# A change to a kernel

A Trainium2 kernel in Tile. Each change is traced through the code before it is run; then its result is given, and at the end why.

## The inputs

From the reference program:

~~~python
kernel_name = 'mk_adj_seq_d2_adj_512_4fa527'
~~~

The reference program's inputs, by name, type and shape:

~~~text
x: float32 [2708, 512]
adj: int32 [2708, 2708]
L0_gnn_Wq: float32 [512, 512]
L0_gnn_bq: float32 [512]
L0_gnn_Wk: float32 [512, 512]
L0_gnn_bk: float32 [512]
L0_gnn_Wv: float32 [512, 512]
L0_gnn_bv: float32 [512]
L0_gnn_Wo: float32 [512, 512]
L0_gnn_bo: float32 [512]
L0_gnn_W1: float32 [2048, 512]
L0_gnn_b1: float32 [2048]
L0_gnn_W2: float32 [512, 2048]
L0_gnn_b2: float32 [512]
L0_gnn_ln1_g: float32 [512]
L0_gnn_ln1_b: float32 [512]
L0_gnn_ln2_g: float32 [512]
L0_gnn_ln2_b: float32 [512]
L1_gnn_Wq: float32 [512, 512]
L1_gnn_bq: float32 [512]
L1_gnn_Wk: float32 [512, 512]
L1_gnn_bk: float32 [512]
L1_gnn_Wv: float32 [512, 512]
L1_gnn_bv: float32 [512]
L1_gnn_Wo: float32 [512, 512]
L1_gnn_bo: float32 [512]
L1_gnn_W1: float32 [2048, 512]
L1_gnn_b1: float32 [2048]
L1_gnn_W2: float32 [512, 2048]
L1_gnn_b2: float32 [512]
L1_gnn_ln1_g: float32 [512]
L1_gnn_ln1_b: float32 [512]
L1_gnn_ln2_g: float32 [512]
L1_gnn_ln2_b: float32 [512]
~~~

## The kernel

This version passes the check below. Parts that the changes do not touch are left out, as marked.

~~~python
from contextlib import ExitStack
import concourse.bass as bass
import concourse.tile as tile
from concourse import mybir
from concourse.masks import make_identity
from concourse._compat import with_exitstack
F32 = mybir.dt.float32
I32 = mybir.dt.int32
U16 = mybir.dt.uint16
BF16 = mybir.dt.bfloat16
AF = mybir.ActivationFunctionType
ALU = mybir.AluOpType
AX = mybir.AxisListType
PSUM = bass.MemoryType.PSUM
DRAM = bass.MemoryType.DRAM
P = 128
DM = 512
NH = 8
DK = DM // NH
FF = 2048
NC = DM // P
NP = NH // 2
NFC = FF // P
TB = 512
KB = 512
EPS = 1e-5
NEG = -1.0e9
LOWEST = -3.0e38
SAFE = 60.0
LIST = 24
SEG = 247
CAPS = (22, 14, 13, 12, 12, 11, 11, 10, 10, 9, 9, 9, 9, 8, 8, 8, 7, 7, 7, 6, 5, 3)
# ... lines 33 to 42 stand in the diff
    N = x.shape[0]
    NT = (N + P - 1) // P
    NKB = (N + KB - 1) // KB
    blocks = [(b, min(TB, N - b)) for b in range(0, N, TB)]
    const = ctx.enter_context(tc.tile_pool(name="const", bufs=1))
    big = ctx.enter_context(tc.tile_pool(name="big", bufs=1))
    dram = ctx.enter_context(tc.tile_pool(name="dram", bufs=1, space=DRAM))
    ident = const.tile([P, P], F32, name="ident")
    make_identity(nc, ident)
    mhalf = const.tile([P, 1], F32, name="mhalf")
    nc.gpsimd.memset(mhalf, -0.5)
    qT_d = dram.tile([DM, N], F32, name="qT_d")
    cT_d = dram.tile([DM, N], F32, name="cT_d")
    x1_d = dram.tile([N, DM], F32, name="x1_d")
    x1T_d = dram.tile([DM, N], F32, name="x1T_d")
    def chunked(ap):
        return ap.rearrange("(c p) n -> p c n", p=P)
    def spread(pool, vec, name):
        t = pool.tile([P, DM], F32, name=name)
        nc.sync.dma_start(out=t, in_=vec.to_broadcast([P, DM]))
        return t
    def project(w, srcT):
        kT = big.tile([P, NP, N], F32, tag="kT", name="kT")
        v = big.tile([P, NT, DM], F32, tag="v", name="v")
        with tc.tile_pool(name="pw", bufs=1) as pw, tc.tile_pool(
            name="px", bufs=3
        ) as px, tc.tile_pool(name="pp", bufs=4, space=PSUM) as pp:
            xs = {}
            def load(i):
                b, bw = blocks[i]
                xs[i] = px.tile([P, NC, TB], F32, tag="xg", name="xg")
                nc.sync.dma_start(out=xs[i][:, :, :bw], in_=chunked(srcT)[:, :, b : b + bw])
# ... lines 75 to 79 left out
            bk = pw.tile([P, NC], F32, name="bk")
            nc.sync.dma_start(out=bk, in_=w["bk"])
            bq = pw.tile([P, NC], F32, name="bq")
# ... lines 83 to 89 left out
                    ps = pp.tile([P, TB], F32, tag="ps", name="ps")
# ... lines 91 to 101 left out
                qs = px.tile([P, NC, TB], F32, tag="qs", name="qs", bufs=2)
                for m in range(NC):
                    ps = pp.tile([P, TB], F32, tag="ps", name="ps")
# ... lines 105 to 118 left out
                    ps = pp.tile([P, TB], F32, tag="ps", name="ps")
# ... lines 120 to 129 left out
    def attend(kT, v):
        with tc.tile_pool(name="aq", bufs=2) as aq, tc.tile_pool(
            name="am", bufs=2
        ) as am, tc.tile_pool(name="asc", bufs=4) as asc, tc.tile_pool(
            name="apt", bufs=6
        ) as apt, tc.tile_pool(name="asm", bufs=4) as asm, tc.tile_pool(
            name="ps_s", bufs=2, space=PSUM
        ) as ps_s, tc.tile_pool(name="ps_t", bufs=2, space=PSUM) as ps_t, tc.tile_pool(
# ... lines 138 to 144 left out
                aj = am.tile([P, N], I32, tag="aj", name="aj", bufs=1)
# ... lines 146 to 148 left out
                dg = asm.tile([P, P], F32, tag="dg", name="dg", bufs=1)
# ... lines 150 to 163 left out
                    ps = ps_s.tile([P, 2, KB], F32, tag="ps", name="ps")
# ... lines 165 to 252 left out
            def finish(t, j, s, rb, ct):
                weigh(t, j, s, rb, ct)
                if j == NP - 1:
                    q0, r = t * P, min(P, N - t * P)
                    nc.gpsimd.dma_start(out=chunked(cT_d)[:, :, q0 : q0 + r], in_=ct[:, :, :r])
# ... lines 258 to 269 left out
    def feed_forward(w, src, dst, dstT):
        w1 = big.tile([P, NC, FF], F32, tag="kT", name="w1")
        w2 = big.tile([P, NFC, DM], F32, tag="v", name="w2")
        with tc.tile_pool(name="fw", bufs=1) as fw, tc.tile_pool(
            name="fx", bufs=2
        ) as fx, tc.tile_pool(name="fh", bufs=NFC) as fh, tc.tile_pool(
            name="fs", bufs=4
        ) as fs, tc.tile_pool(name="ps_o", bufs=2, space=PSUM) as ps_o, tc.tile_pool(
            name="ps_t", bufs=2, space=PSUM
        ) as ps_t, tc.tile_pool(name="ps_f", bufs=3, space=PSUM) as ps_f:
# ... lines 280 to 287 left out
            def load(i):
                b, bw = blocks[i]
                cg = fx.tile([P, NC, TB], F32, tag="cg", name="cg")
                nc.sync.dma_start(out=cg[:, :, :bw], in_=chunked(cT_d)[:, :, b : b + bw])
                xs = []
                for t0 in range(0, bw, P):
                    r = min(P, bw - t0)
                    xt = fs.tile([P, DM], F32, tag="xt", name="xt", bufs=6)
                    nc.sync.dma_start(out=xt[:r], in_=src[b + t0 : b + t0 + r, :])
                    nc.gpsimd.tensor_tensor(xt[:r], xt[:r], bo[:r], ALU.add)
                    xs.append(xt)
                inputs[i] = (cg, xs)
# ... lines 300 to 397 left out
            hs = after_attention(0)
            hT = turn(0, hs)
            for i in range(len(blocks)):
# ... lines 401 to 405 left out
                if more:
                    hT = turn(i + 1, hs_next)
                finish(i, hs, fts)
                if more:
                    hs = hs_next
    for n, w in enumerate(layers):
        last = n == len(layers) - 1
        kT, v = project(w, xT if n == 0 else x1T_d)
        attend(kT, v)
        feed_forward(w, x if n == 0 else x1_d, out if last else x1_d, None if last else x1T_d)
@with_exitstack
def by_edges(ctx: ExitStack, tc: tile.TileContext, x, xT, adj, layers, out, good):
    nc = tc.nc
    N = x.shape[0]
    NT = (N + P - 1) // P
    LW = N - (NT - 1) * P
    NL = len(layers)
    assert len(CAPS) == NT and max(CAPS) < LIST
    by_hand = (mybir.EngineType.PE, mybir.EngineType.Activation, mybir.EngineType.SP)
    ctx.enter_context(tc.manual_schedule(engines=set(by_hand)))
    const = ctx.enter_context(tc.tile_pool(name="const", bufs=1))
    dram = ctx.enter_context(tc.tile_pool(name="dram", bufs=1, space=DRAM))
# ... lines 428 to 436 stand in the diff
    nc.gpsimd.memset(ones, 1.0)
    mhalf = const.tile([P, 1], F32, name="mhalf")
    nc.gpsimd.memset(mhalf, -0.5)
    idx = const.tile([P, NT, LIST], I32, name="idx")
    minus = const.tile([P, NT, LIST], F32, name="minus")
    ident_i = const.tile([P, NT], I32, name="ident_i")
    flags = const.tile([P, 4 + NL], F32, name="flags")
    nc.vector.memset(flags, 1.0)
    kv_d = [dram.tile([N, 2 * DM], F32, name=f"kv_d{n}") for n in range(NL)]
    q_d = [dram.tile([N, DM], F32, name=f"q_d{n}") for n in range(NL)]
    q_own = dram.tile([N, DM], F32, name="q_own")
    zT_d = [None] + [dram.tile([NT, P, NC, P], F32, name=f"zT_d{n}") for n in range(1, NL)]
    xb_d = [None] + [dram.tile([N, DM], F32, name=f"xb_d{n}") for n in range(1, NL)]
    rec_d = dram.tile([N, 32], F32, name="rec_d")
    def chunked(ap):
        return ap.rearrange("(c p) n -> p c n", p=P)
    def matrix(w, name, tag):
        src = chunked(w[name])
        t = wts.tile([P, src.shape[1], src.shape[2]], F32, tag=tag, name=tag)
        k = max(1, src.shape[1] // 4)
        for c in range(0, src.shape[1], k):
            nc.sync.dma_start(out=t[:, c : c + k, :], in_=src[:, c : c + k, :])
        return t
    def row(w, name, tag=None):
        t = rows.tile([P, DM], F32, tag=tag or name, name=name)
        nc.sync.dma_start(out=t, in_=w[name].to_broadcast([P, DM]))
        return t
    def given_column(w, name):
        t = small.tile([P, NC], F32, tag=name, name=name, bufs=1)
        nc.sync.dma_start(out=t, in_=w[name])
# ... lines 467 to 739 stand in the diff
        nc.sync.dma_start(out=q_own[g * P : g * P + r, :], in_=xr[:r])
    def checked():
        longer = small.tile([P, NT], F32, tag="longer", name="longer", bufs=1)
        for g in range(NT):
            nc.gpsimd.tensor_copy(longer[:, g : g + 1], minus[:, g, CAPS[g] : CAPS[g] + 1])
        most = small.tile([P, 1], F32, tag="most", name="most", bufs=1)
        nc.vector.tensor_reduce(most, longer, AX.X, ALU.max)
        nc.vector.tensor_scalar(flags[:, 1:2], most, 0.0, None, ALU.is_lt)
        least = small.tile([P, 2], F32, tag="least", name="least", bufs=1)
        nc.vector.memset(least, 0.0)
        nc.vector.tensor_reduce(least[:, 0:1], minus[:, : NT - 1, 0], AX.X, ALU.min)
        nc.vector.tensor_copy(least[:LW, 1:2], minus[:LW, NT - 1, 0:1])
        nc.vector.tensor_scalar(flags[:, 2:4], least, 0.0, None, ALU.is_equal)
    def fetch(n, to, table, g):
        r = size(g)
        if n == 0:
            gather(to[:r], table, ident_i[:r, g : g + 1])
        else:
            nc.sync.dma_start(out=to[:r], in_=table[g * P : g * P + r, :])
    def gather(to, table, s):
        nc.gpsimd.indirect_dma_start(
            out=to,
            out_offset=None,
            in_=table[:, :],
            in_offset=bass.IndirectOffsetOnAxis(ap=s, axis=0),
            bounds_check=N - 1,
            oob_is_err=False,
        )
    def asked(n, g):
        r = size(g)
        q = at.tile([P, DM], F32, tag="q", name="q", bufs=2)
        if n == 0 and g not in blocks[0] + blocks[1]:
            gather(q[:r], q_d[0], ident_i[:r, g : g + 1])
        else:
# ... lines 774 to 780 stand in the diff
        chunks = [(a, b - a) for a, b in zip(cuts, cuts[1:])]
        sc = at.tile([P, LIST, NH], F32, tag="sc", name="sc", bufs=2)
        p = at.tile([P, LIST, NH], F32, tag="p", name="p", bufs=2)
        acc = at.tile([P, SLOTS, DM], F32, tag="acc", name="acc", bufs=2)
        def load(s0, c):
            kv = at.tile([P, SLOTS, 2 * DM], F32, tag="kv", name="kv", bufs=KVB)
            for s in range(s0, s0 + c):
                gather(kv[:r, s - s0, :], kv_d[n], idx[:r, g, s : s + 1])
            return kv
        def weights(kv, s0, c):
            nc.vector.tensor_tensor(
                kv[:r, :c, :DM],
                kv[:r, :c, :DM],
                q[:r].unsqueeze(1).to_broadcast([r, c, DM]),
                ALU.mult,
            )
            nc.vector.tensor_reduce(
                sc[:r, s0 : s0 + c, :],
                kv[:r, :c, :DM].rearrange("p s (h d) -> p s h d", d=DK),
                AX.X,
                ALU.add,
            )
        def weigh(kv, s0, c):
# ... lines 804 to 808 left out
            for i in range(1, c):
                for h in range(NH):
                    hd = slice(h * DK, (h + 1) * DK)
                    nc.scalar.activation(
# ... lines 813 to 815 left out
                        scale=p[:r, s0 + i, h : h + 1],
# ... lines 817 to 828 left out
        before = None
# ... lines 830 to 859 left out
        got[g] = cx
# ... lines 861 to 885 left out
    class Layer:
        def __init__(self, n, w):
            self.n, self.w, self.w1, self.w2 = n, w, [], []
        def load_first(self):
            w = self.w
            self.wo = matrix(w, "Wo", "wo")
            self.bv = column(w, "bv")
            if self.n == 0:
                self.bo = row(w, "bo")
            self.g1 = row(w, "ln1_g")
            self.nb2 = column(w, "b2")
            nc.vector.tensor_scalar(self.nb2, self.nb2, -1.0, None, ALU.mult)
            self.b1 = small.tile([P, NFC], F32, tag="b1", name="b1", bufs=1)
            nc.sync.dma_start(out=self.b1, in_=w["b1"])
        def load_w1(self, j):
            t = wts.tile([P, NC, 2 * P], F32, tag=f"w1_{j}", name="w1")
            nc.sync.dma_start(
                out=t, in_=chunked(self.w["W1"])[:, :, 2 * P * j : 2 * P * (j + 1)]
            )
            self.w1.append(t)
        def load_w2(self, j):
            t = wts.tile([P, 2, DM], F32, tag=f"w2_{j}", name="w2")
            nc.sync.dma_start(out=t, in_=chunked(self.w["W2"])[:, 2 * j : 2 * j + 2, :])
            self.w2.append(t)
        def load_second(self, temp):
            w = self.w
            def sum_of(one, tag, other):
                t, u = row(w, one, tag), temp()
                nc.sync.dma_start(out=u, in_=other.to_broadcast([P, DM]))
                nc.vector.tensor_tensor(t, t, u, ALU.add)
                return t
            self.e1b2 = sum_of("ln1_b", "e1b2", w["b2"])
            self.g2 = row(w, "ln2_g")
            if self.n == NL - 1:
                self.e2 = row(w, "ln2_b", "e2")
            else:
                self.e2 = sum_of("ln2_b", "e2", layers[self.n + 1]["bo"])
# ... lines 923 to 929 left out
        def queries(self, block, pool=None):
            n = self.n
            if pool is not None:
                both = at.tile([P, SLOTS, 2 * DM], F32, tag="kv", name="zTs", bufs=KVB)
# ... lines 934 to 939 left out
                    zT = dn.tile([P, NC, P], F32, tag="zT", name="zT", bufs=1)
# ... lines 941 to 947 left out
        def query(self, g, zT):
            n, r = self.n, size(g)
            q = project(lambda c: zT[:, c, :r], r, self.wq, "q")
            qs = dn.tile([P, DM], F32, tag="row", name="qs", bufs=3)
            nc.vector.scalar_tensor_tensor(
                qs[:r], q[:r], DK**-0.5, self.bq[:r], ALU.mult, ALU.add
            )
            nc.sync.dma_start(out=q_d[n][g * P : g * P + r, :], in_=qs[:r])
        def attended(self, block, got):
            hs = []
            for g in block:
                r = size(g)
                cx = got.pop(g)
                xb = dn.tile([P, DM], F32, tag="row", name="xb", bufs=3)
                fetch(self.n, xb, x if self.n == 0 else xb_d[self.n], g)
                cT = dn.tile([P, NC, P], F32, tag="cT", name="cT", bufs=2)
                flip(cx, r, cT[:, :, :r], self.bv)
                o = project(lambda c: cT[:, c, :r], r, self.wo, "o")
                h = dn.tile([P, DM], F32, tag="h", name="h", bufs=4)
                nc.vector.tensor_tensor(h[:r], o[:r], xb[:r], ALU.add)
                if self.n == 0:
                    nc.vector.tensor_tensor(h[:r], h[:r], self.bo[:r], ALU.add)
                norm(h, r, self.g1, self.e1b2)
                hs.append(h)
            return hs
# ... lines 973 to 980 left out
        def feed_forward(self, block, hs, hT):
# ... lines 982 to 1015 left out
            for g, a, h in zip(block, accs, hs):
# ... lines 1017 to 1020 left out
                if self.n == NL - 1:
                    nc.gpsimd.indirect_dma_start(
                        out=out,
                        out_offset=bass.IndirectOffsetOnAxis(ap=ident_i[:r, g : g + 1], axis=0),
                        in_=z[:r],
                        in_offset=None,
                        bounds_check=N - 1,
                        oob_is_err=False,
# ... lines 1029 to 1031 left out
        def keys_values(self, block, zs):
            n = self.n + 1
            kvs = at.tile([P, SLOTS, 2 * DM], F32, tag="kv", name="kvs", bufs=KVB)
            for i, (g, z) in enumerate(zip(block, zs)):
                r = size(g)
                zT = dn.tile([P, NC, P], F32, tag="cT", name="zT", bufs=2)
                if r < P:
                    nc.gpsimd.memset(zT, 0.0)
                flip(z, r, zT[:, :, :r], self.nbo)
                kv = kvs[:, i, :]
                k = project(lambda c: zT[:, c, :r], r, self.kv[0], "k")
                nc.vector.tensor_tensor(kv[:r, :DM], k[:r], self.bk[:r], ALU.add)
                v = project(lambda c: zT[:, c, :r], r, self.kv[1], "v")
                nc.scalar.copy(kv[:r, DM:], v[:r])
                nc.gpsimd.indirect_dma_start(
                    out=kv_d[n][:, :],
                    out_offset=bass.IndirectOffsetOnAxis(ap=ident_i[:r, g : g + 1], axis=0),
                    in_=kv[:r],
                    in_offset=None,
                    bounds_check=N - 1,
                    oob_is_err=False,
# ... lines 1053 to 1098 stand in the diff
            more = k + 1 < NB
            asking = iter(())
# ... lines 1101 to 1107 stand in the diff
                if f in (0, 3, 6, 9):
                    next(asking, None)
# ... lines 1110 to 1117 stand in the diff
                    nxt.load_w1(f // 2)
                    if f > 2:
                        nxt.load_w2(f // 2 - 1)
                if f == 5 and behind:
                    now.keys_values(*behind)
# ... lines 1123 to 1154 stand in the diff
    nc.tensor.matmul(pr[:1, :1], ones[:, :1], held, start=True, stop=True)
    nc.vector.tensor_copy(good, pr[:1, :1])
def gnn_transformer(tc: tile.TileContext, x, xT, adj, layers, out):
    nc = tc.nc
    with tc.tile_pool(name="result", bufs=1) as result:
        good = result.tile([1, 1], F32, name="good")
        by_edges(tc, x, xT, adj, layers, out, good)
        redo = result.tile([1, 1], I32, name="redo")
        nc.vector.tensor_scalar(redo, good, P - 0.5, None, ALU.is_lt)
        again = nc.values_load(redo[0:1, 0:1], min_val=0, max_val=1)
        with tc.If(again > 0):
            by_rows(tc, x, xT, adj, layers, out)
_MATRICES = ("Wq", "Wk", "Wv", "Wo", "W1", "W2")
_COLUMNS = ("bq", "bk", "b1")
_ROWS = ("bv", "bo", "b2", "ln1_g", "ln1_b", "ln2_g", "ln2_b")
def kernel(**inputs):
# ... lines 1171 to 1173 left out
    from concourse import mybir as _mybir
    from concourse.bass_utils import run_bass_kernel_spmd as _run
# ... lines 1176 to 1180 left out
        return nc.dram_tensor(name, a.shape, _mybir.dt.from_np(a.dtype), kind="ExternalInput").ap()
    x = _np.asarray(inputs["x"])
    xa, xTa = given("in_x", x), given("in_xT", x.T)
    adj = given("in_adj", _np.asarray(inputs["adj"]))
# ... lines 1185 to 1199 left out
~~~

## The check

Each version is built for the chip and then run in the instruction-level simulator with its race detector on. The run must end, and the outputs must be finite and agree with the reference within bounds. A version can fail by a data race, a semaphore race, a deadlock, NaN or inf, wrong values, a read of memory that it has not written, or a refusal by the build. The simulator fills memory that was never written with NaN and refuses most reads of bytes that still belong to an earlier tile. Tile gives a tile its slot at its first write; tiles of one tag take their slots in the order in which the code first writes them, while other ready work may be reordered; a deadlock over slots is found when the kernel is built.

## Change 1, to the kernel above

~~~diff
--- before.py
+++ after.py
@@ -33,10 +33,11 @@
 SLOTS = 2
 KVB = 5
 CXB = 3
-AHEAD = 4
-LEAD = 1.5
-RANKED = 15
-OWN = 18
+AHEAD = 7
+XB = 256
+LEAD = 2
+RANKED = 13
+OWN = 17
 @with_exitstack
 def by_rows(ctx: ExitStack, tc: tile.TileContext, x, xT, adj, layers, out):
     nc = tc.nc
@@ -428,9 +429,11 @@
     wts = ctx.enter_context(tc.tile_pool(name="wts", bufs=1))
     rows = ctx.enter_context(tc.tile_pool(name="rows", bufs=1))
     small = ctx.enter_context(tc.tile_pool(name="small", bufs=4))
+    dn = ctx.enter_context(tc.tile_pool(name="dn", bufs=2))
     ps_a = ctx.enter_context(tc.tile_pool(name="ps_a", bufs=1, space=PSUM))
     ps_f = ctx.enter_context(tc.tile_pool(name="ps_f", bufs=2, space=PSUM))
     ps = ctx.enter_context(tc.tile_pool(name="ps", bufs=4, space=PSUM))
+    at = None
     ident = const.tile([P, P], F32, name="ident")
     make_identity(nc, ident)
     ones = const.tile([P, P], F32, name="ones")
@@ -467,273 +470,292 @@
         return t
     def turned_row(col, name, scale):
         t = rows.tile([P, DM], F32, tag=name, name=name)
+        dg = dn.tile([P, NC, P], F32, tag="row", name="dg", bufs=3)
+        for c in range(NC):
+            nc.vector.tensor_scalar(
+                dg[:, c, :], ident, col[:, c : c + 1], scale, ALU.mult, ALU.mult
+            )
+        yield t
         pr = ps.tile([P, DM], F32, tag="g", name="pr")
         for c in range(NC):
-            dg = small.tile([P, P], F32, tag="dg", name="dg", bufs=1)
-            nc.vector.tensor_scalar(dg, ident, col[:, c : c + 1], scale, ALU.mult, ALU.mult)
-            nc.tensor.matmul(pr[:, c * P : (c + 1) * P], ones, dg, start=True, stop=True)
+            nc.tensor.matmul(pr[:, c * P : (c + 1) * P], ones, dg[:, c, :], start=True, stop=True)
         nc.vector.tensor_copy(t, pr)
-        return t
     def project(xs, r, wm, name):
         o = ps.tile([P, DM], F32, tag="g", name=name)
         for c in range(NC):
             nc.tensor.matmul(o[:r], xs(c), wm[:, c, :], start=(c == 0), stop=(c == NC - 1))
         return o
+    def finish(steps):
+        for _ in steps:
+            pass
     def column(w, name):
         t = small.tile([P, NC], F32, tag=name, name=name, bufs=1)
         nc.sync.dma_start(out=t, in_=w[name].rearrange("o (c p) -> p (o c)", p=P))
         return t
     def size(g):
         return min(P, N - g * P)
-    def first(w, meanwhile):
-        with tc.tile_pool(name="pa", bufs=2) as pa:
-            codes = [pa.tile([P, N], F32, tag=f"code{i}", name="code", bufs=1) for i in range(2)]
-            def halves(code, kind, i):
-                return code.bitcast(kind).rearrange("p (n two) -> p n two", two=2)[:, :, i]
-            for code in codes:
-                nc.gpsimd.iota(
-                    halves(code, U16, 0),
-                    [[1, N]],
-                    base=1,
-                    channel_multiplier=0,
-                    allow_small_or_imprecise_dtypes=True,
-                )
-            diag = pa.tile([P, P], I32, tag="diag", name="diag", bufs=1)
-            nc.gpsimd.tensor_copy(diag, ident)
-            parts = [(m, min(SEG, N - m)) for m in range(0, N, SEG)]
-            eighth = pa.tile([P, NT, len(parts)], F32, tag="eighth", name="eighth", bufs=1)
-            nc.gpsimd.memset(eighth[:, NT - 1, :], 0.0)
-            top = pa.tile([P, NT, LIST], F32, tag="top", name="top", bufs=1)
-            nc.gpsimd.memset(top[:, NT - 1, :], 0.0)
-            rec = pa.tile([P, NT, 32], F32, tag="rec", name="rec", bufs=1)
-            nc.gpsimd.memset(rec, 0.0)
+    def lists_of(pa):
+        codes = [pa.tile([P, N], F32, tag=f"code{i}", name="code", bufs=1) for i in range(2)]
+        def halves(code, kind, i):
+            return code.bitcast(kind).rearrange("p (n two) -> p n two", two=2)[:, :, i]
+        for code in codes:
             nc.gpsimd.iota(
-                rec[:, :, LIST : LIST + 1],
-                [[P, NT], [1, 1]],
-                base=0,
-                channel_multiplier=1,
-                allow_small_or_imprecise_dtypes=True,
-            )
-            by = pa.tile([P, LIST], F32, tag="by", name="by", bufs=1)
-            nc.gpsimd.iota(
-                by,
-                [[-1, LIST]],
-                base=LIST,
+                halves(code, U16, 0),
+                [[1, N]],
+                base=1,
                 channel_multiplier=0,
                 allow_small_or_imprecise_dtypes=True,
             )
-            tri = pa.tile([P, P], F32, tag="tri", name="tri", bufs=1)
-            nc.gpsimd.affine_select(
-                tri,
-                ones,
-                [[1, P]],
-                ALU.is_gt,
-                0.0,
-                base=0,
-                channel_multiplier=-1,
-            )
-            new = pa.tile([P, NT, 32], F32, tag="new", name="new", bufs=1)
-            nc.gpsimd.memset(new, 0.0)
-            nc.gpsimd.dma_start(
-                out=rec_d[: (NT - 1) * P, :].rearrange("(g p) c -> p g c", p=P),
-                in_=new[:, : NT - 1, :],
-            )
-            nc.gpsimd.dma_start(out=rec_d[(NT - 1) * P :, :], in_=new[:LW, NT - 1, :])
-            def lists(t):
-                q0, r = t * P, size(t)
-                aj = pa.tile([P, N], I32, tag="aj", name="aj")
-                nc.sync.dma_start(out=aj[:r], in_=adj[q0 : q0 + r, :])
-                nc.gpsimd.tensor_tensor(
-                    aj[:r, q0 : q0 + r], aj[:r, q0 : q0 + r], diag[:r, :r], ALU.add
+        diag = pa.tile([P, P], I32, tag="diag", name="diag", bufs=1)
+        nc.gpsimd.tensor_copy(diag, ident)
+        parts = [(m, min(SEG, N - m)) for m in range(0, N, SEG)]
+        eighth = pa.tile([P, NT, len(parts)], F32, tag="eighth", name="eighth", bufs=1)
+        nc.gpsimd.memset(eighth[:, NT - 1, :], 0.0)
+        top = pa.tile([P, NT, LIST], F32, tag="top", name="top", bufs=1)
+        nc.gpsimd.memset(top[:, NT - 1, :], 0.0)
+        rec = pa.tile([P, NT, 32], F32, tag="rec", name="rec", bufs=1)
+        nc.gpsimd.memset(rec, 0.0)
+        nc.gpsimd.iota(
+            rec[:, :, LIST : LIST + 1],
+            [[P, NT], [1, 1]],
+            base=0,
+            channel_multiplier=1,
+            allow_small_or_imprecise_dtypes=True,
+        )
+        by = pa.tile([P, LIST], F32, tag="by", name="by", bufs=1)
+        nc.gpsimd.iota(
+            by,
+            [[-1, LIST]],
+            base=LIST,
+            channel_multiplier=0,
+            allow_small_or_imprecise_dtypes=True,
+        )
+        tri = pa.tile([P, P], F32, tag="tri", name="tri", bufs=1)
+        nc.gpsimd.affine_select(
+            tri,
+            ones,
+            [[1, P]],
+            ALU.is_gt,
+            0.0,
+            base=0,
+            channel_multiplier=-1,
+        )
+        new = pa.tile([P, NT, 32], F32, tag="new", name="new", bufs=1)
+        nc.gpsimd.memset(new, 0.0)
+        nc.gpsimd.dma_start(
+            out=rec_d[: (NT - 1) * P, :].rearrange("(g p) c -> p g c", p=P),
+            in_=new[:, : NT - 1, :],
+        )
+        nc.gpsimd.dma_start(out=rec_d[(NT - 1) * P :, :], in_=new[:LW, NT - 1, :])
+        def lists(t):
+            q0, r = t * P, size(t)
+            aj = pa.tile([P, N], I32, tag="aj", name="aj")
+            nc.sync.dma_start(out=aj[:r], in_=adj[q0 : q0 + r, :])
+            nc.gpsimd.tensor_tensor(
+                aj[:r, q0 : q0 + r], aj[:r, q0 : q0 + r], diag[:r, :r], ALU.add
+            )
+            code = codes[t % 2]
+            nc.scalar.activation(halves(code, BF16, 1)[:r], aj[:r], AF.Square)
+            tops = pa.tile([P, len(parts), 8], F32, tag="tops", name="tops")
+            for k, (m, mw) in enumerate(parts):
+                nc.vector.max(out=tops[:r, k, :], in_=code[:r, m : m + mw])
+            nc.gpsimd.tensor_copy(eighth[:r, t, :], tops[:r, :, 7])
+            left = tops.rearrange("p k e -> p (k e)")
+            for k in range(0, LIST, 8):
+                nc.vector.max(out=top[:r, t, k : k + 8], in_=left[:r])
+                if k + 8 < LIST:
+                    cb = pa.tile([P, len(parts) * 8], F32, tag="cb", name="cb")
+                    nc.vector.match_replace(
+                        out=cb[:r],
+                        in_to_replace=top[:r, t, k : k + 8],
+                        in_values=left[:r],
+                        imm_value=0.0,
+                    )
+                    left = cb
+        def ranked():
+            big = lambda name: pa.tile([P, NT, LIST], F32, tag=name, name=name, bufs=1)
+            has = big("has")
+            nc.vector.tensor_scalar(has, top, 0.5, None, ALU.is_gt)
+            low = top.bitcast(U16).rearrange("p t (e two) -> p t e two", two=2)[:, :, :, 0]
+            count = pa.tile([P, NT], F32, tag="count", name="count", bufs=1)
+            nc.vector.tensor_reduce(count, has, AX.X, ALU.add)
+            hot = big("hot")
+            nc.vector.tensor_tensor(
+                hot,
+                count.unsqueeze(2).to_broadcast([P, NT, LIST]),
+                by.unsqueeze(1).to_broadcast([P, NT, LIST]),
+                ALU.is_equal,
+            )
+            before = big("before")
+            half = NT // 2
+            halved = lambda big: big.rearrange("p (h t) e -> p h t e", h=2)
+            b2, h2 = halved(before), halved(hot)
+            nc.vector.memset(b2[:, :, 0, :], 0.0)
+            for t in range(1, half):
+                nc.vector.tensor_tensor(
+                    b2[:, :, t, :], b2[:, :, t - 1, :], h2[:, :, t - 1, :], ALU.add
                 )
-                code = codes[t % 2]
-                nc.scalar.activation(halves(code, BF16, 1)[:r], aj[:r], AF.Square)
-                tops = pa.tile([P, len(parts), 8], F32, tag="tops", name="tops")
-                for k, (m, mw) in enumerate(parts):
-                    nc.vector.max(out=tops[:r, k, :], in_=code[:r, m : m + mw])
-                nc.gpsimd.tensor_copy(eighth[:r, t, :], tops[:r, :, 7])
-                left = tops.rearrange("p k e -> p (k e)")
-                for k in range(0, LIST, 8):
-                    nc.vector.max(out=top[:r, t, k : k + 8], in_=left[:r])
-                    if k + 8 < LIST:
-                        cb = pa.tile([P, len(parts) * 8], F32, tag="cb", name="cb")
-                        nc.vector.match_replace(
-                            out=cb[:r],
-                            in_to_replace=top[:r, t, k : k + 8],
-                            in_values=left[:r],
-                            imm_value=0.0,
-                        )
-                        left = cb
-            def ranked():
-                big = lambda name: pa.tile([P, NT, LIST], F32, tag=name, name=name, bufs=1)
-                has = big("has")
-                nc.vector.tensor_scalar(has, top, 0.5, None, ALU.is_gt)
-                low = top.bitcast(U16).rearrange("p t (e two) -> p t e two", two=2)[:, :, :, 0]
-                count = pa.tile([P, NT], F32, tag="count", name="count", bufs=1)
-                nc.vector.tensor_reduce(count, has, AX.X, ALU.add)
-                hot = big("hot")
+            a2 = pa.tile([P, 2, LIST], F32, tag="sum0", name="sum0", bufs=1)
+            nc.vector.tensor_tensor(a2, b2[:, :, half - 1, :], h2[:, :, half - 1, :], ALU.add)
+            nc.vector.tensor_tensor(
+                b2[:, 1, :, :],
+                b2[:, 1, :, :],
+                a2[:, 0, :].unsqueeze(1).to_broadcast([P, half, LIST]),
+                ALU.add,
+            )
+            a = pa.tile([P, LIST], F32, tag="sum1", name="sum1", bufs=1)
+            nc.vector.tensor_tensor(a, a2[:, 0, :], a2[:, 1, :], ALU.add)
+            run = pa.tile([P, LIST], F32, tag="run0", name="run0", bufs=1)
+            nc.vector.memset(run[:, 0:1], 0.0)
+            nc.vector.tensor_copy(run[:, 1:], a[:, : LIST - 1])
+            step, k = 1, 1
+            while step < LIST:
+                nxt = pa.tile([P, LIST], F32, tag=f"run{k}", name=f"run{k}", bufs=1)
+                nc.vector.tensor_copy(nxt[:, :step], run[:, :step])
                 nc.vector.tensor_tensor(
-                    hot,
-                    count.unsqueeze(2).to_broadcast([P, NT, LIST]),
-                    by.unsqueeze(1).to_broadcast([P, NT, LIST]),
-                    ALU.is_equal,
+                    nxt[:, step:], run[:, step:], run[:, : LIST - step], ALU.add
                 )
-                before = big("before")
-                half = NT // 2
-                halved = lambda big: big.rearrange("p (h t) e -> p h t e", h=2)
-                b2, h2 = halved(before), halved(hot)
-                nc.vector.memset(b2[:, :, 0, :], 0.0)
-                for t in range(1, half):
-                    nc.vector.tensor_tensor(
-                        b2[:, :, t, :], b2[:, :, t - 1, :], h2[:, :, t - 1, :], ALU.add
+                run, step, k = nxt, 2 * step, k + 1
+            nc.vector.tensor_tensor(
+                before, before, run.unsqueeze(1).to_broadcast([P, NT, LIST]), ALU.add
+            )
+            at = pa.tile([P, NT], F32, tag="at", name="at", bufs=1)
+            for h in range(2):
+                ts = slice(h * half, (h + 1) * half)
+                pr = ps.tile([P, DM], F32, tag="g", name="pr")
+                w = half * LIST
+                nc.tensor.matmul(
+                    pr[:, :w],
+                    tri,
+                    hot[:, ts, :].rearrange("p t e -> p (t e)"),
+                    start=True,
+                    stop=False,
+                )
+                nc.tensor.matmul(
+                    pr[:, :w],
+                    ones,
+                    before[:, ts, :].rearrange("p t e -> p (t e)"),
+                    start=False,
+                    stop=True,
+                )
+                nc.vector.tensor_tensor(
+                    hot[:, ts, :].rearrange("p t e -> p (t e)"),
+                    hot[:, ts, :].rearrange("p t e -> p (t e)"),
+                    pr[:, :w],
+                    ALU.mult,
+                )
+                nc.vector.tensor_reduce(at[:, ts], hot[:, ts, :], AX.X, ALU.add)
+            ranks = pa.tile([P, NT], I32, tag="ranks", name="ranks", bufs=1)
+            nc.vector.tensor_copy(ranks, at)
+            nc.vector.tensor_tensor(rec[:, :, :LIST], has, low, ALU.mult)
+            moved = []
+            for t in range(NT):
+                r = size(t)
+                move = nc.gpsimd.indirect_dma_start(
+                    out=rec_d[:, :],
+                    out_offset=bass.IndirectOffsetOnAxis(ap=ranks[:r, t : t + 1], axis=0),
+                    in_=rec[:r, t, :],
+                    in_offset=None,
+                    bounds_check=N - 1,
+                    oob_is_err=False,
+                )
+                tc.declare_no_dep(move.ins, group="moved", reason="no two tokens have one rank")
+                tc.add_to_no_dep_group("moved", move.ins)
+                moved.append(move)
+            back = nc.sync.dma_start(
+                out=new[:, : NT - 1, :],
+                in_=rec_d[: (NT - 1) * P, :].rearrange("(g p) c -> p g c", p=P),
+            )
+            rest = nc.sync.dma_start(out=new[:LW, NT - 1, :], in_=rec_d[(NT - 1) * P :, :])
+            for load in (back, rest):
+                for move in moved:
+                    tc.add_manual_dep(
+                        load.ins,
+                        move.ins.name,
+                        mybir.DependencyInfo(
+                            mybir.DependencyClass.Sync, mybir.DependencyReason.DATA
+                        ),
+                        reason="every list is in its place",
                     )
-                a2 = pa.tile([P, 2, LIST], F32, tag="sum0", name="sum0", bufs=1)
-                nc.vector.tensor_tensor(a2, b2[:, :, half - 1, :], h2[:, :, half - 1, :], ALU.add)
-                nc.vector.tensor_tensor(
-                    b2[:, 1, :, :],
-                    b2[:, 1, :, :],
-                    a2[:, 0, :].unsqueeze(1).to_broadcast([P, half, LIST]),
-                    ALU.add,
-                )
-                a = pa.tile([P, LIST], F32, tag="sum1", name="sum1", bufs=1)
-                nc.vector.tensor_tensor(a, a2[:, 0, :], a2[:, 1, :], ALU.add)
-                run = pa.tile([P, LIST], F32, tag="run0", name="run0", bufs=1)
-                nc.vector.memset(run[:, 0:1], 0.0)
-                nc.vector.tensor_copy(run[:, 1:], a[:, : LIST - 1])
-                step, k = 1, 1
-                while step < LIST:
-                    nxt = pa.tile([P, LIST], F32, tag=f"run{k}", name=f"run{k}", bufs=1)
-                    nc.vector.tensor_copy(nxt[:, :step], run[:, :step])
-                    nc.vector.tensor_tensor(
-                        nxt[:, step:], run[:, step:], run[:, : LIST - step], ALU.add
-                    )
-                    run, step, k = nxt, 2 * step, k + 1
-                nc.vector.tensor_tensor(
-                    before, before, run.unsqueeze(1).to_broadcast([P, NT, LIST]), ALU.add
-                )
-                at = pa.tile([P, NT], F32, tag="at", name="at", bufs=1)
-                for h in range(2):
-                    ts = slice(h * half, (h + 1) * half)
-                    pr = ps.tile([P, DM], F32, tag="g", name="pr")
-                    w = half * LIST
-                    nc.tensor.matmul(
-                        pr[:, :w],
-                        tri,
-                        hot[:, ts, :].rearrange("p t e -> p (t e)"),
-                        start=True,
-                        stop=False,
-                    )
-                    nc.tensor.matmul(
-                        pr[:, :w],
-                        ones,
-                        before[:, ts, :].rearrange("p t e -> p (t e)"),
-                        start=False,
-                        stop=True,
-                    )
-                    nc.vector.tensor_tensor(
-                        hot[:, ts, :].rearrange("p t e -> p (t e)"),
-                        hot[:, ts, :].rearrange("p t e -> p (t e)"),
-                        pr[:, :w],
-                        ALU.mult,
-                    )
-                    nc.vector.tensor_reduce(at[:, ts], hot[:, ts, :], AX.X, ALU.add)
-                ranks = pa.tile([P, NT], I32, tag="ranks", name="ranks", bufs=1)
-                nc.vector.tensor_copy(ranks, at)
-                nc.vector.tensor_tensor(rec[:, :, :LIST], has, low, ALU.mult)
-                moved = []
-                for t in range(NT):
-                    r = size(t)
-                    move = nc.gpsimd.indirect_dma_start(
-                        out=rec_d[:, :],
-                        out_offset=bass.IndirectOffsetOnAxis(ap=ranks[:r, t : t + 1], axis=0),
-                        in_=rec[:r, t, :],
-                        in_offset=None,
-                        bounds_check=N - 1,
-                        oob_is_err=False,
-                    )
-                    tc.declare_no_dep(move.ins, group="moved", reason="no two tokens have one rank")
-                    tc.add_to_no_dep_group("moved", move.ins)
-                    moved.append(move)
-                back = nc.sync.dma_start(
-                    out=new[:, : NT - 1, :],
-                    in_=rec_d[: (NT - 1) * P, :].rearrange("(g p) c -> p g c", p=P),
-                )
-                rest = nc.sync.dma_start(out=new[:LW, NT - 1, :], in_=rec_d[(NT - 1) * P :, :])
-                for load in (back, rest):
-                    for move in moved:
-                        tc.add_manual_dep(
-                            load.ins,
-                            move.ins.name,
-                            mybir.DependencyInfo(
-                                mybir.DependencyClass.Sync, mybir.DependencyReason.DATA
-                            ),
-                            reason="every list is in its place",
-                        )
-                nc.vector.tensor_copy(ident_i, new[:, :, LIST])
-                nc.vector.tensor_scalar(
-                    idx, new[:, :, :LIST], 1.0, 1.0, ALU.max, ALU.subtract
-                )
-                nc.vector.tensor_scalar(
-                    minus, new[:, :, :LIST], 0.0, NEG, ALU.is_equal, ALU.mult
-                )
-                most = pa.tile([P, 1], F32, tag="most", name="most", bufs=1)
-                nc.vector.tensor_reduce(most, eighth, AX.XY, ALU.max)
-                nc.vector.tensor_scalar(flags[:, 0:1], most, 0.5, None, ALU.is_le)
-            xg = {}
-            def load(i):
-                b, bw = i * TB, min(TB, N - i * TB)
-                xg[i] = pa.tile([P, NC, TB], F32, tag="xg", name="xg")
+            nc.gpsimd.tensor_copy(ident_i, new[:, :, LIST])
+            nc.gpsimd.tensor_scalar(idx, new[:, :, :LIST], 1.0, 1.0, ALU.max, ALU.subtract)
+            nc.gpsimd.tensor_scalar(
+                minus, new[:, :, :LIST], 0.0, NEG, ALU.is_equal, ALU.mult
+            )
+            most = pa.tile([P, 1], F32, tag="most", name="most", bufs=1)
+            nc.vector.tensor_reduce(most, eighth, AX.XY, ALU.max)
+            nc.vector.tensor_scalar(flags[:, 0:1], most, 0.5, None, ALU.is_le)
+        return lists, ranked
+    def first(w, meanwhile):
+        nonlocal at
+        made, xg = [], {}
+        def load(i):
+            b, bw = i * XB, min(XB, N - i * XB)
+            if bw > 0:
+                xg[i] = wts.tile([P, NC, XB], F32, tag=f"w1_{5 + i % 3}", name="xg")
                 nc.sync.dma_start(out=xg[i][:, :, :bw], in_=chunked(xT)[:, :, b : b + bw])
-            def tokens(t):
-                i, c0 = t * P // TB, t * P % TB
-                return lambda c: xg[i][:, c, c0 : c0 + size(t)]
-            cols = given_column(w, "bq"), given_column(w, "bk")
-            load(0)
-            wk = matrix(w, "Wk", "wk")
-            bq = turned_row(cols[0], "bq", DK**-0.5)
-            bk = turned_row(cols[1], "bk", 1.0)
-            wv = matrix(w, "Wv", "wv")
-            lists(0)
-            wq = matrix(w, "Wq", "wq")
-            done, made = 1, []
-            def written():
-                t, kv, qs = made.pop(0)
-                r = size(t)
-                nc.scalar.dma_start(out=kv_d[0][t * P : t * P + r, :], in_=kv[:r])
-                nc.scalar.dma_start(out=q_d[0][t * P : t * P + r, :], in_=qs[:r])
-            for t in range(NT):
-                if t % (TB // P) == 1 and (t + 3) * P < N:
-                    load(t * P // TB + 1)
-                while done < min(NT, 1 + LEAD * (t + 1)):
+        def written():
+            t, kv, qs = made.pop(0)
+            r = size(t)
+            nc.scalar.dma_start(out=kv_d[0][t * P : t * P + r, :], in_=kv[:r])
+            nc.scalar.dma_start(out=q_d[0][t * P : t * P + r, :], in_=qs[:r])
+        cols = given_column(w, "bq"), given_column(w, "bk")
+        load(0)
+        wk = matrix(w, "Wk", "wk")
+        turning = turned_row(cols[1], "bk", 1.0)
+        bk = next(turning)
+        finish(turning)
+        turning = turned_row(cols[0], "bq", DK**-0.5)
+        bq = next(turning)
+        wv = matrix(w, "Wv", "wv")
+        wq = None
+        def tokens(t, beside):
+            i, c0 = t * P // XB, t * P % XB
+            if c0 == 0 and t > 0:
+                load(i + 1)
+            r = size(t)
+            xs = lambda c: xg[i][:, c, c0 : c0 + r]
+            kv = wts.tile([P, 2 * DM], F32, tag=f"w2_{5 + t % 3}", name="kvs")
+            k = project(xs, r, wk, "k")
+            nc.vector.tensor_tensor(kv[:r, :DM], k[:r], bk[:r], ALU.add)
+            v = project(xs, r, wv, "v")
+            nc.scalar.copy(kv[:r, DM:], v[:r])
+            beside()
+            q = project(xs, r, wq, "q")
+            qs = dn.tile([P, DM], F32, tag="row", name="qs", bufs=3)
+            nc.vector.scalar_tensor_tensor(qs[:r], q[:r], DK**-0.5, bq[:r], ALU.mult, ALU.add)
+            made.append((t, kv, qs))
+        with tc.tile_pool(name="pa", bufs=2) as pa:
+            lists, ranked = lists_of(pa)
+            done = 0
+            def beside():
+                nonlocal done, wq
+                if t == 0:
+                    wq = matrix(w, "Wq", "wq")
+                while done < min(NT, 1 + LEAD * t):
                     lists(done)
                     done += 1
-                if t == RANKED:
-                    ranked()
-                r = size(t)
-                xs = tokens(t)
-                kv = pa.tile([P, 2 * DM], F32, tag="kvs", name="kvs")
-                k = project(xs, r, wk, "k")
-                nc.vector.tensor_tensor(kv[:r, :DM], k[:r], bk[:r], ALU.add)
-                v = project(xs, r, wv, "v")
-                nc.scalar.copy(kv[:r, DM:], v[:r])
-                q = project(xs, r, wq, "q")
-                qs = pa.tile([P, DM], F32, tag="qs", name="qs")
-                nc.vector.scalar_tensor_tensor(
-                    qs[:r], q[:r], DK**-0.5, bq[:r], ALU.mult, ALU.add
-                )
-                made.append((t, kv, qs))
-                own = OWN <= t < OWN + 2
-                while len(made) > (0 if own or t in (RANKED, NT - 1) else 1):
+                if t == 0:
+                    load(1)
+                    finish(turning)
+            for t in range(RANKED):
+                tokens(t, beside)
+                if t > 0:
                     written()
-                meanwhile(t, lambda: pa.tile([P, DM], F32, tag="qs", name="temp"))
-                for g in blocks[t - OWN] if own else ():
-                    own_queries(pa, g, bq, wq)
-    def own_queries(pool, g, bq, wq):
+            written()
+            ranked()
+        at = ctx.enter_context(tc.tile_pool(name="at", bufs=2))
+        for t in range(RANKED, NT):
+            tokens(t, lambda: None)
+            written()
+            for g in blocks[t - OWN] if OWN <= t < OWN + 2 else ():
+                own_queries(g, bq, wq)
+            meanwhile(t)
+    def own_queries(g, bq, wq):
         r = size(g)
-        xr = pool.tile([P, DM], F32, tag="qs", name="xr")
+        xr = dn.tile([P, DM], F32, tag="row", name="xr", bufs=3)
         gather(xr[:r], x, ident_i[:r, g : g + 1])
-        zT = pool.tile([P, 2 * DM], F32, tag="kvs", name="xrT")[:, :DM]
-        zT = zT.rearrange("p (c t) -> p c t", t=P)
+        zT = dn.tile([P, NC, P], F32, tag="cT", name="zT", bufs=2)
         flip(xr, r, zT[:, :, :r])
         q = project(lambda c: zT[:, c, :r], r, wq, "q")
         nc.vector.scalar_tensor_tensor(xr[:r], q[:r], DK**-0.5, bq[:r], ALU.mult, ALU.add)
@@ -774,7 +796,7 @@
             table = q_own if n == 0 else q_d[n]
             nc.sync.dma_start(out=q[:r], in_=table[g * P : g * P + r, :])
         return q
-    def attention(n, at, peak, g, q, got):
+    def attention(n, peak, g, q, got):
         r, S = size(g), CAPS[g]
         k = (S + SLOTS - 1) // SLOTS
         cuts = [-(-S * i // k) for i in range(k + 1)]
@@ -1053,46 +1075,67 @@
                 )
                 nc.sync.dma_start(out=zT_d[n][g], in_=zT)
                 nc.sync.dma_start(out=xb_d[n][g * P : g * P + r, :], in_=z[:r])
-    stack = ctx.enter_context(ExitStack())
     now = Layer(0, layers[0])
-    def meanwhile(t, temp):
-        if t == RANKED:
-            now.load_first()
-            now.load_second(temp)
-        if t > RANKED + 1 and len(now.w1) < NFC // 2:
-            for _ in range(3):
-                if len(now.w1) < NFC // 2:
-                    now.load_w1(len(now.w1))
-                    now.load_w2(len(now.w2))
     blocks = [(NT - 1, NT - 2)] + [
         (i, NT - 3 - i) for i in (*range(5, 8), *range(5), *range(8, NT // 2 - 1))
     ]
     NB = len(blocks)
     order = [g for block in blocks for g in block]
+    def attend(n, got):
+        peak = small.tile([P, NT], F32, tag="peak", name="peak", bufs=1)
+        nc.vector.memset(peak, 0.0)
+        q = asked(n, order[0])
+        for i, g in enumerate(order):
+            after = asked(n, order[i + 1]) if i + 1 < NT else None
+            yield from attention(n, peak, g, q, got)
+            q = after
+        nc.vector.tensor_reduce(flags[:, 4 + n : 5 + n], peak, AX.X, ALU.max)
+        nc.vector.tensor_scalar(
+            flags[:, 4 + n : 5 + n], flags[:, 4 + n : 5 + n], SAFE, None, ALU.is_le
+        )
+    def through(k):
+        while blocks[k][-1] not in got:
+            next(ahead)
+    got = {}
+    ahead = attend(0, got)
+    early = {}
+    def meanwhile(t):
+        if t == RANKED:
+            now.load_first()
+        if t == RANKED + 1:
+            now.load_second(temp)
+        if t > RANKED + 1:
+            for _ in range(2):
+                if len(now.w2) < 5:
+                    (now.load_w2 if len(now.w2) < len(now.w1) else now.load_w1)(len(now.w2))
+        if t > OWN:
+            for _ in range(3):
+                if len(got) < CXB:
+                    next(ahead)
+        if t == NT - 2:
+            through(0)
+            early[0] = now.attended(blocks[0], got)
+    def temp():
+        return dn.tile([P, DM], F32, tag="row", name="temp", bufs=3)
     first(layers[0], meanwhile)
-    dn = stack.enter_context(tc.tile_pool(name="dn", bufs=2))
-    at = stack.enter_context(tc.tile_pool(name="at", bufs=2))
+    for j in range(len(now.w1), NFC // 2):
+        now.load_w1(j)
+        now.load_w2(j)
     behind, pool = None, []
     for n in range(NL):
         last = n == NL - 1
         nxt = None if last else Layer(n + 1, layers[n + 1])
-        peak = small.tile([P, NT], F32, tag="peak", name="peak", bufs=1)
-        nc.vector.memset(peak, 0.0)
-        got = {}
-        def attend():
-            q = asked(n, order[0])
-            for i, g in enumerate(order):
-                after = asked(n, order[i + 1]) if i + 1 < NT else None
-                yield from attention(n, at, peak, g, q, got)
-                q = after
-        ahead = attend()
-        def through(k):
-            while blocks[k][-1] not in got:
-                next(ahead)
-        through(0)
-        while pool:
-            now.query(*pool.pop(0))
-        hs = now.attended(blocks[0], got)
+        if n > 0:
+            got = {}
+            ahead = attend(n, got)
+            through(0)
+            while pool:
+                now.query(*pool.pop(0))
+            for k in range(4, AHEAD):
+                finish(now.queries(blocks[k]))
+            hs = now.attended(blocks[0], got)
+        else:
+            hs = early[0]
         hT = now.turned(blocks[0], hs)
         behind = None
         for k, block in enumerate(blocks):
@@ -1101,7 +1144,7 @@
             if n > 0 and k + AHEAD < NB:
                 asking = now.queries(blocks[k + AHEAD])
             for f, zs in enumerate(now.feed_forward(block, hs, hT)):
-                steps = 1 + (n > 0 and f % 2)
+                steps = 1 + (f % (4 if n == 0 else 2) == 1)
                 while f < NFC and len(got) < CXB - 1 and steps:
                     next(ahead, None)
                     steps -= 1
@@ -1110,8 +1153,14 @@
                 if not last and k == 0 and f == 1:
                     now.load_next()
                 if not last and k == 0 and f == 8:
-                    now.bk = turned_row(now.cols[1], "bk", 1.0)
-                    nxt.bq = turned_row(now.cols[0], "bq", DK**-0.5)
+                    turning = [
+                        turned_row(now.cols[1], "bk", 1.0),
+                        turned_row(now.cols[0], "bq", DK**-0.5),
+                    ]
+                    now.bk, nxt.bq = [next(turn) for turn in turning]
+                if not last and k == 0 and f == 10:
+                    for turn in turning:
+                        finish(turn)
                 if k == 1 and n == 0 and f == 8:
                     checked()
                 if not last and not more and f % 2 and f < NFC:
@@ -1123,32 +1172,27 @@
                     behind = None
                 if not last and not more and f in (7, 9):
                     i = f - 7
-                    for _ in nxt.queries(blocks[i] + blocks[i + 1], pool):
-                        pass
+                    finish(nxt.queries(blocks[i] + blocks[i + 1], pool))
                 if more and f == 11:
                     through(k + 1)
                     hs_next = now.attended(blocks[k + 1], got)
                 if not last and not more and f == 6:
                     nxt.load_first()
-            for _ in asking:
-                pass
+            finish(asking)
             if not last:
                 behind = (block, zs)
             if more:
                 hs = hs_next
                 hT = now.turned(blocks[k + 1], hs)
+        finish(ahead)
         if not last:
             nxt.wq = now.wq
-            for _ in range(4):
+            for _ in range(2):
                 nxt.query(*pool.pop(0))
             now.keys_values(*behind)
             nxt.load_w2(NFC // 2 - 1)
-            nxt.load_second(lambda: dn.tile([P, DM], F32, tag="row", name="temp", bufs=3))
+            nxt.load_second(temp)
             now = nxt
-        nc.vector.tensor_reduce(flags[:, 4 + n : 5 + n], peak, AX.X, ALU.max)
-        nc.vector.tensor_scalar(
-            flags[:, 4 + n : 5 + n], flags[:, 4 + n : 5 + n], SAFE, None, ALU.is_le
-        )
     held = small.tile([P, 1], F32, tag="held", name="held", bufs=1)
     nc.vector.tensor_reduce(held, flags, AX.X, ALU.min)
     pr = ps.tile([P, DM], F32, tag="g", name="pr")
~~~

### Trace

1. The diff in order.
 - Constants: `AHEAD` 4→7, `XB = 256` new, `LEAD` 2, `RANKED` 13, `OWN` 17.
 - `dn` opens early; `at = None`, bound later through `nonlocal`.
 - `turned_row` becomes a generator. Its `dg` moves to `dn` tag `row` (3 slots of 2 KiB).
 - `lists_of(pa)` holds the list code. `ident_i`, `idx` and `minus` are now written by gpsimd.
 - `first`: `xg` uses tags `w1_5..7`, `kvs` uses `w2_5..7`, `qs` uses `row`. `pa` closes after trip 12, then `at` opens.
 - `own_queries` uses `row` and `cT`.
 - `attend` moves out and takes `n`. `meanwhile` loads weights, steps `ahead`, and runs `through(0)` and `attended` at `t == NT - 2`.
 - The main loop takes layer 0's `hs` from `early`. For n > 0 it adds `finish(now.queries(blocks[k]))` for k 4..6.
 - Stepping changes to `f % 4` or `f % 2`. `turned_row` is split over f = 8 and f = 10.
 - `range(4)` queries at the layer end become `range(2)`. The flags reduction moves into `attend`.

2. Sizes. `len(CAPS) == NT` gives NT = 22, so 2689 ≤ N ≤ 2816. `halved` needs an even NT, and 22 is even. The last group is 21 and starts at row 2688.

3. Do the borrowed weight slots collide? `xg` is [128, 4, 256] and a `w1` tile is [128, 4, 256], both 4 KiB. `kvs` is 1024 floats and a `w2` tile is 2×512 floats. Trip 0 has block 0 loaded, and `beside` loads block 1. Trip 2 loads block 2 (`w1_7`), trip 4 loads block 3 (`w1_5`, whose block 0 was last read at t = 1), and trip 20 asks for block 11, where `bw <= 0` skips it. `meanwhile` loads weights only up to index 4, starting at t = 15, one pair per trip. Indices 5..7 load after `first`. No live tile is displaced.

4. Does `wq` exist before its use? `tokens(0, beside)` projects k and v, then `beside()` assigns `wq` and finishes `turning`, and only then does `project(xs, r, wq, "q")` run. `bk` is finished earlier. The `nonlocal` names all have bindings in `first`. Closed.

5. Does `pa` beside `dn` fit? Taking N near 2708 for scale, two codes and two `aj` take 4 × 10832 = 43328 bytes. Adding `diag` 512, `eighth` about 992, `top` 2112, `rec` 2816, `by` 96, `tri` 512, `new` 2816, `tops` and `cb` 1408, three `big` tiles 6336 and small ones about 1200 gives about 62.1 KB. The visible part of `at` is `kv` 40960, `acc` 8192, `q` 4096, `sc` and `p` 3072, together 56320, plus the `cx` tiles, whose allocation is left out. Three 2 KiB `cx` slots would bring it to 62464. The old version held `dn` and `at` together, so `pa` replaces about an equal amount. The exact total cannot be formed. No overflow is shown.

6. Can the two early `dg` tiles block tag `row`? They hold two of three slots from f = 8 to f = 10 at k = 0 of layer 0. The visible `xb` requests come at f = 11, after `finish(turn)`. No visible cycle results.

7. Are the gpsimd writes to `idx`, `minus` and `ident_i` legal? They are SBUF to SBUF, and of the memories the Trainium skill's "GPSIMD Engine Reference" bars only PSUM. Any cross-core read needs a wait, and the framework tracks these tiles. Closed.

8. Is `kv_d[0]` complete when attention first gathers from it? Its only writer in layer 0 is `nc.scalar.dma_start(out=kv_d[0][t * P : t * P + r, :], in_=kv[:r])`, once per trip. The reader is `gather(kv[:r, s - s0, :], kv_d[n], idx[:r, g, s : s + 1])`, whose indices are neighbour token numbers over the whole range 0..N-1.
 - Trip 17: `own_queries` for groups 21 and 20. No attention yet, because `t > OWN` is false.
 - Trip 18: tokens 18 are written, groups 5 and 14 get own queries, then `next(ahead)` starts `attention(0, peak, 21, ...)`. Rows from 19 × 128 = 2432 up are not written. The exact yield points are left out.
 - Trip 20: rows up to 2687 are written. `through(0)` runs `while blocks[k][-1] not in got: next(ahead)`, so attention of groups 21 and 20 must finish, whatever the yield points. `attended(blocks[0], got)` then consumes both.
 - Trip 21 is the first to write rows 2688..N-1, after those gathers.

9. Could dependency tracking put the last write first? The gather is traced before that write. The relation recorded is write after read, which keeps the write behind the gather. Dependency tracking does not make an earlier-traced read wait for a later writer. Manual order on Activation also keeps the write where it stands.

10. Do the lists really name rows from 2688 up? `diag` is added to `adj`, so each token's own number is in its list. Rank is decided by `count` through `by`, and within one count by `tri` and `before`, so later tokens come last. Group 21 holds the last members of the smallest-count classes, and neighbours spread over the whole range. The adjacency itself is an input, so this leg is very likely rather than proved.

11. Is there an independent case for layer 1? `nxt.query(*pool.pop(0))` now runs twice before `through(0)`, and each call handles one `g`. That writes `q_d[1]` for two groups. `attend(1, got)` asks for `order[0]` and `order[1]`. When i = 1 starts it runs `after = asked(n, order[2])`, with `order[2] = 5`. `through(0)` needs i = 1 finished, since `blocks[0][-1] = 20 = order[1]`. The remaining `while pool: now.query(...)` comes only after `through(0)`. The pool filling is left out, but two calls cannot cover three groups. `nc.sync.dma_start(out=q[:r], in_=table[...])` therefore reads 128 rows of `q_d[1]` that nothing has written. This does not depend on the adjacency. The old `range(4)` covered `order[0..3]`.

12. Do the added `finish(now.queries(blocks[k]))` calls help? They cover blocks 4..6 and also follow `through(0)`. Group 5 is in block 1, so the gap stays.

13. Weighing. Two reads precede their writers. The layer 0 gather of `kv_d[0]` is met first, at the latest in trip 20. The layer 1 read of `q_d[1]` rows of group 5 is certain on every schedule. Neither is a race, because each pair is ordered, but in the wrong direction. The memory holds the NaN fill, so the fault could also be reported as NaN. The forecast names the cause: a DRAM tile is read before it is written.

Verdict before the run: it reads memory that it has not written, or goes out of bounds (chance of passing: 5 in 100).

### Result

The version produced NaN or inf.

~~~text
NonfiniteError: kv_d0_101 has 4096 nan elements, 20% of the runs that the gather moves
~~~

## Trying a fix

Step 8 found it: 4096 NaN elements are 4 rows of `2 * DM`, and 4 being 20% implies 20 rows, which fits group 21 gathering `kv_d[0]` early. Attention must follow trip `NT - 1`. Step 11's `range(2)` is the same slip in `q_d[1]`, mended too.

~~~diff
--- before.py
+++ after.py
@@ -1109,9 +1109,5 @@
                 if len(now.w2) < 5:
                     (now.load_w2 if len(now.w2) < len(now.w1) else now.load_w1)(len(now.w2))
-        if t > OWN:
-            for _ in range(3):
-                if len(got) < CXB:
-                    next(ahead)
-        if t == NT - 2:
+        if t == NT - 1:
             through(0)
             early[0] = now.attended(blocks[0], got)
@@ -1188,5 +1184,5 @@
         if not last:
             nxt.wq = now.wq
-            for _ in range(2):
+            for _ in range(4):
                 nxt.query(*pool.pop(0))
             now.keys_values(*behind)
~~~

`meanwhile(NT - 1)` follows the last `written()`, so every row of `kv_d[0]` and `q_d[0]` is stored before the first gather. Four queries cover `order[0]` to `order[3]`, ahead of the read of `order[2]`. No tile is added, so space stays as built. What remains is a later fault that the NaN hid. Passing is likely. Chance of passing: 83 in 100.

The patched version passed the check.

The pass confirms the order for `kv_d[0]`; the patched version was not run on a chip. The patch cures the fault. It gives up the attention steps of trips 18 to 20 beside the projections, and takes back the change's `range(2)`. No run tested that hunk alone: the first fault stopped the only run without it. By the code, `range(3)` would already cover `order[2]`, but whether `order[3]` is asked for before `through(0)` returns hangs on yield points in left-out lines; it was not tried. That the pool hands out its groups in `order` also rests on left-out lines.

## Why change 1 failed

The deciding rule is how the framework tracks dependencies: a read traced before a write is not made to wait for it. In the starting kernel `attend` ran after `first` returned, and four queries preceded `through(0)`, which protected `kv_d[0]` and `q_d[1]`. A chip would be harmed too, by the code's own order: the gather would fetch leftover DRAM contents as keys and values (not run).

The trace in hindsight. The cause was reached; the result was reported as NaN, which step 13 allowed for, while its forecast named a read before the write. Step 8 decided it, with step 9 ruling out a later write being put first.

Step 10's spread of neighbours was a likelihood. The message bears out only that four rows of one gather named tokens not yet written; in trips 18 and 19 such tokens need not be 2688 or above. Two details are off without touching the outcome: step 4's remark on `nonlocal` does not hold for `at`, which is bound in `by_edges`, and step 8's "once per trip" does not hold for trip 0, whose rows are written in trip 1. Step 8's yield points and step 5's `cx` tiles lay in left-out lines.

The second fault, step 11's early read of `q_d[1]` for group 5, was not reached by the failing run. It rests on the printed code, with the filling of the pool left out; the patched version lacks it.

To carry over. When a read of a DRAM table is moved ahead of some of the table's writes, check that the write of every row the read may name is traced before it, since dependency tracking does not hold a read for a write traced later. A gather by data-dependent index may name any row.
